# A change to a kernel

A Trainium2 kernel in raw Bass. Each change is traced through the code before it is run; then its result is given, and at the end why.

## The inputs

From the reference program:

~~~python
kernel_name = 'mk_macaron_d1_jaxref_r8_663ae5'
_drawn_inputs = setup_inputs
def setup_inputs(seed: int=0):
    np.random.seed(seed)
    _w = jnp.asarray
    def _L0_attn_setup():
        import jax, jax.numpy as jnp
        import numpy as np
        import math
        DIM_EMB = 128
        DIM_QK = 128
        DIM_V = 128
        NORM_FACT = 1.0 / math.sqrt(DIM_EMB)
        key = jax.random.key(seed)
        k0, k1, k2, k3 = jax.random.split(key, 4)
        x = jax.random.normal(k0, (4, 512, DIM_EMB), dtype=jnp.float32)
        s = 1.0 / math.sqrt(DIM_EMB)
        Wq = jax.random.uniform(k1, (DIM_QK, DIM_EMB), jnp.float32, -s, s)
        Wk = jax.random.uniform(k2, (DIM_QK, DIM_EMB), jnp.float32, -s, s)
        Wv = jax.random.uniform(k3, (DIM_V, DIM_EMB), jnp.float32, -s, s)
        return {'x': x, 'Wq': Wq, 'Wk': Wk, 'Wv': Wv}
    _L0_attn_in = _L0_attn_setup()
    def _L0_ffn_setup():
        import jax, jax.numpy as jnp
        import numpy as np
        TOP_K = 8
        key = jax.random.key(seed)
        ks = jax.random.split(key, 6)
        B, S, D, F, E = (2, 128, 128, 64, 64)
        x = jax.random.normal(ks[0], (B, S, D), dtype=jnp.float32)
        centroids = jax.random.normal(ks[1], (E, D), dtype=jnp.float32) * 0.05
        expert_biases = jnp.zeros((E,), dtype=jnp.float32)
        Ws_up = jax.random.normal(ks[2], (D, F), dtype=jnp.float32) / np.sqrt(D)
        Ws_down = jax.random.normal(ks[3], (F, D), dtype=jnp.float32) / np.sqrt(F)
        W_up = jax.random.normal(ks[4], (E, D, F), dtype=jnp.float32) / np.sqrt(D)
        W_down = jax.random.normal(ks[5], (E, F, D), dtype=jnp.float32) / np.sqrt(F)
        return {'x': x, 'centroids': centroids, 'expert_biases': expert_biases, 'Ws_up': Ws_up, 'Ws_down': Ws_down, 'W_up': W_up, 'W_down': W_down}
    _L0_ffn_in = _L0_ffn_setup()
    _d = {'L0_attn_x': _L0_attn_in['x'], 'L0_attn_Wq': _L0_attn_in['Wq'], 'L0_attn_Wk': _L0_attn_in['Wk'], 'L0_attn_Wv': _L0_attn_in['Wv'], 'L0_ffn_centroids': _L0_ffn_in['centroids'], 'L0_ffn_expert_biases': _L0_ffn_in['expert_biases'], 'L0_ffn_Ws_up': _L0_ffn_in['Ws_up'], 'L0_ffn_Ws_down': _L0_ffn_in['Ws_down'], 'L0_ffn_W_up': _L0_ffn_in['W_up'], 'L0_ffn_W_down': _L0_ffn_in['W_down']}
    _x0 = _d['L0_attn_x']
    _d['L0_attn_x'] = jax.random.normal(jax.random.fold_in(jax.random.key(seed), 1), (1, 2048, 128), dtype=_x0.dtype)
    del _x0
    return _d
def setup_inputs(seed=0):
    import zlib
    import numpy as np
    out = dict(_drawn_inputs(seed))
    spreads = {'L0_ffn_expert_biases': (0.0, 0.1)}
    factors = {}
    for name, (base, spread) in spreads.items():
        noise = np.random.default_rng([zlib.crc32(name.encode()), seed]).standard_normal(out[name].shape)
        drawn = base * np.exp(spread * noise) if base else spread * noise
        out[name] = jnp.asarray(drawn.astype(out[name].dtype))
    for name, factor in factors.items():
        out[name] = (out[name] * factor).astype(out[name].dtype)
    return out
~~~

## The kernel

This version passes the check below. Parts that the changes do not touch are left out, as marked.

~~~python
from contextlib import ExitStack
import concourse.bass as bass
from concourse import mybir
F32 = mybir.dt.float32
F32R = mybir.dt.float32r
ALU = mybir.AluOpType
ACT = mybir.ActivationFunctionType
AX = mybir.AxisListType.X
P = 128
CH = 512
TPC = CH // P
EPS = 1e-5
TOP = 8
LAG = 4
NS, NG, NGP = 3, 3, 5
NB = 5
FIRST_DMA = 5
GAP, EVERY = 12, 8
GT = 2
PRE = 8
LEAD = 2
T_XT, T_AFF = 12, 13
SHARE = (0, 0, 1, 7)
LOWEST = -3.4e38
TINY = 1e-15
def macaron_kernel(nc, x_d, wup_d, wdn_d, wsup_d, wsdn_d, cent_d, bias_d, wq_d, wk_d, wv_d, gates_d, out_d):
    T, D = x_d.shape
    E = cent_d.shape[1]
    F = wsup_d.shape[1]
    assert D == P and 2 * F == P and 2 * E == P and T % CH == 0
    NT = T // P
    NCH = T // CH
    PAIRS = E // 2
    UNITS = PAIRS + 1
    NQ = NT // GT
    GW = GT * P
    KB = T // CH
    NORM = 1.0 / float(D) ** 0.5
    NR = 4
    WP = 8
    PW = E * F // WP
    BY_PE = list(range(1, FIRST_DMA)) + list(range(FIRST_DMA + GAP, UNITS, EVERY))
    BY_DMA = [u for u in range(1, UNITS) if u not in BY_PE]
    ND, NP = len(BY_DMA), len(BY_PE)
    SP = 2
    x_v = x_d.rearrange("(t p) d -> p t d", p=P)
    out_v = out_d.rearrange("(t p) d -> p t d", p=P)
    with ExitStack() as ctx:
        def sb(name, shape, dt=F32, stack=ctx):
            return stack.enter_context(nc.sbuf_tensor(name, shape, dt))
        def sem(name):
            return ctx.enter_context(nc.semaphore(name))
        x = sb("x", [P, NT, D])
        ident = sb("ident", [P, P])
        spread = sb("spread", [P, E], F32R)
        wup = [sb("wup_hi", [P, E * F], F32R), sb("wup_lo", [P, E * F], F32R)]
        wdn = [sb("wdn_hi", [P, PAIRS, D], F32R), sb("wdn_lo", [P, PAIRS, D], F32R)]
        early = ctx.enter_context(ExitStack())
        xnT_b = [sb("xnT_hi_b", [P, 2, CH], F32R, early)]
        xn_b, cwT_b1 = sb("xn_b", [P, TPC, D], F32, early), sb("cwT_b1", [P, CH], F32R, early)
        xnT_b.append(sb("xnT_lo_b", [P, 2, CH], F32R, early))
        biased_b, aff_b = sb("biased_b", [P, TPC, E], F32, early), sb("aff_b", [P, TPC, E], F32, early)
        early.close()
# ... lines 64 to 66 left out
        SM = E + F + 3 * D
# ... lines 68 to 71 left out
        cen = [s[:, 0:E] for s in small]
        wsup = [s[:, E:E + F] for s in small]
        wq, wk, wv = ([s[:, E + F + i * D:E + F + (i + 1) * D] for s in small] for i in range(3))
        cwT_0 = sb("cwT_0", [P, CH], F32R)
        stat = sb("stat", [P, 2, TPC, 6])
        mv = sb("mv", [P, 2, TPC, 2])
        rs = sb("rs", [P, 2, 4, TPC])
        rec = sb("rec", [P, TPC, E])
        sil = sb("sil", [P, TPC, E])
        rest = sb("rest", [P, TPC, E])
        top = sb("top", [P, TPC, TOP])
        wsum = sb("wsum", [P, 2, TPC])
        cw2 = sb("cw2", [P, TPC, 2 * E])
        ffn = ctx.enter_context(ExitStack())
        sel = sb("sel", [P, NP, 2, F], F32R, ffn)
        gates = sb("gates", [E, CH], F32, ffn)
        wide = sb("wide", [P, NB, CH], F32, ffn)
        xnT_a = [sb("xnT_hi_a", [P, 2, CH], F32R, ffn), sb("xnT_lo_a", [P, 2, CH], F32R, ffn)]
        xn_a, cwT_a1 = sb("xn_a", [P, TPC, D], F32, ffn), sb("cwT_a1", [P, CH], F32R, ffn)
        biased_a, aff_a = sb("biased_a", [P, TPC, E], F32, ffn), sb("aff_a", [P, TPC, E], F32, ffn)
        silu = sb("silu", [P, NS, CH], F32, ffn)
        gated = sb("gated", [P, NG, CH], F32, ffn)
        with ExitStack() as first:
            raw = sb("raw", [P, NR, PW], F32, first)
# ... lines 96 to 100 left out
            rawd = sb("rawd", [F, D], F32, first)
        gpart = [sb("gpart_hi", [P, NGP, CH], F32R, ffn), sb("gpart_lo", [P, NGP, CH], F32R, ffn)]
        ffn.close()
        xnT, xn, cwT = [xnT_a, xnT_b], [xn_a, xn_b], [[cwT_0, cwT_a1], [cwT_0, cwT_b1]]
        biased, aff = [biased_a, biased_b], [aff_a, aff_b]
        pT = [sb("pT_hi", [P, 2, NT, GW], F32R), sb("pT_lo", [P, 2, NT, GW], F32R)]
        prow = sb("prow", [P, T])
# ... lines 108 to 111 left out
        oT = sb("oT", [P, GW])
        bank = [ctx.enter_context(nc.psum_tensor(f"bank{i}", [P, CH], F32)) for i in range(4)]
        lrow = ctx.enter_context(nc.psum_tensor("lrow", [P, 4 * CH], F32))
        hid = [lrow[:, 0:CH], lrow[:, CH:2 * CH]]
        gate = [lrow[:, 2 * CH:3 * CH], lrow[:, 3 * CH:4 * CH]]
        yacc = [bank[0], bank[1]]
        mp, mq = bank[2], bank[3]
        tb, ob = [bank[2], bank[3]], [bank[0], bank[1]]
# ... lines 120 to 128 left out
        s_sel = sem("sel_piece_made")
        s_gates, s_gout = sem("gates_copied"), sem("gates_stored")
        s_wide = [sem(f"gates_spread{i}") for i in range(NB)]
        s_hid, s_gate = sem("hidden_ready"), sem("gate_ready")
        s_silu, s_gated = sem("silu_done"), sem("gated_done")
        s_ghi, s_glo, s_glop = sem("gated_hi_done"), sem("gated_lo_done_dve"), sem("gated_lo_done_pool")
        s_down = sem("down_done")
        s_dve = sem("dve_step")
        p_st, p_rs, p_xn, p_xT, p_hi, p_lo = (sem("p_" + n) for n in ("stats", "rstd", "xn", "xT", "hi", "lo"))
        p_aff, p_affs, p_bias, p_max, p_sil, p_top, p_w, p_inv, p_cw, p_cwT, p_cwr = (
            sem("p_" + n) for n in ("aff", "aff_read", "biased", "max", "sil", "top", "w", "inv", "cw", "cwT", "cwT_read"))
# ... lines 140 to 142 left out
        a_l, a_mx, a_exp, a_t, a_thi, a_tlo = (sem("a_" + n) for n in ("logits", "max", "exp", "pT", "pT_hi", "pT_lo"))
        a_o, a_oc, a_oT, a_x = (sem("a_" + n) for n in ("o", "o_copied", "oT", "x"))
# ... lines 145 to 148 left out
        def proj_parts(c, k):
            return [(kT[h][:, c * CH:(c + 1) * CH], qT[h][:, c * CH:(c + 1) * CH],
                     v[h][:, c * TPC:(c + 1) * TPC, :].rearrange("p t d -> p (t d)"))[k] for h in range(2)]
        def pe_unit(R):
            return R // NP * UNITS + BY_PE[R % NP]
        def dma_unit(G):
            return G // ND * UNITS + BY_DMA[G % ND]
        def on_pool(u):
            return u % 2 == 1
        def lows(U, pool):
            units = [u for u in range(UNITS) if on_pool(u) == pool]
            return U // UNITS * len(units) + sum(u <= U % UNITS for u in units)
        def wait_low(eng, U):
            pool = on_pool(U % UNITS)
            eng.wait_ge(s_glop if pool else s_glo, lows(U, pool))
        def flat(t):
            return t[:, :, :].rearrange("p t d -> p (t d)")
        def low_part(eng, U):
            m = P if U % UNITS else F
            eng.wait_ge(s_ghi, U + 1)
            return eng.tensor_tensor(gpart[1][0:m, U % NGP, :], gated[0:m, U % NG, :],
                                     gpart[0][0:m, U % NGP, :].bitcast(F32), ALU.subtract)
        def piece(k, part):
            w = (wup[part], flat(wdn[part]))[k % 2]
            return w[:, (k // 2) * PW:(k // 2 + 1) * PW]
        block = ctx.enter_context(nc.Block())
        @block.sync
        def _(sp):
            def load_x(c):
                sp.dma_start(x[:, c * TPC:(c + 1) * TPC, :], x_v[:, c * TPC:(c + 1) * TPC, :]).then_inc(s_x[c], 16)
            load_x(0)
            for src, lo, n in ((cent_d, 0, E), (wsup_d, E, F), (wq_d, E + F, D),
                               (wk_d, E + F + D, D), (wv_d, E + F + 2 * D, D)):
                sp.dma_start(raws[:, lo:lo + n], src).then_inc(s_small, 16)
            sp.dma_start(rawd[:, :], wsdn_d).then_inc(s_small, 16)
            sp.dma_start(bias[:, :], bias_d.partition_broadcast(P)).then_inc(s_bias, 16)
            def load_piece(k):
                if k >= NR:
                    sp.wait_ge(s_w, k - NR + 1)
                src = (wup_d, wdn_d)[k % 2][:, (k // 2) * PW:(k // 2 + 1) * PW]
                sp.dma_start(raw[:, k % NR, :], src).then_inc(s_raw[k % NR], 16)
            for k in range(PRE + NR):
                if NR <= k < NR + NCH - 1:
                    load_x(k - NR + 1)
                load_piece(k)
            for n in range(2 * NCH):
                sp.wait_ge(s_gates, n + 1)
                sp.dma_start(gates_d[n], gates[:, :]).then_inc(s_gout, 16)
                sp.wait_ge(s_gout, 16 * (n + 1))
                for i, u in enumerate(BY_DMA):
                    G = n * ND + i
                    if n == 0 and NB <= i < NB + 2 * WP - PRE - NR:
                        load_piece(PRE + NR + i - NB)
                    if G >= NB:
                        sp.wait_ge(s_gated, dma_unit(G - NB) + 1)
                    for e in range(2):
                        sp.dma_start(wide[e * F:(e + 1) * F, G % NB, :], gates_d[n, 2 * u - 2 + e, :].partition_broadcast(F)
                                     ).then_inc(s_wide[G % NB], 16)
            for c in range(NCH):
                sp.wait_ge(e_x, NCH + c + 1)
                sp.dma_start(out_v[:, c * TPC:(c + 1) * TPC, :], x[:, c * TPC:(c + 1) * TPC, :]).then_inc(s_out, 16)
            sp.wait_ge(s_out, 16 * NCH)
        @block.gpsimd
        def _(pool):
            steps = [0]
            def link(ins):
                steps[0] += 1
                ins.then_inc(s_pool, 1)
                pool.wait_ge(s_pool, steps[0])
            def rstd(k, n, stats, done):
                pool.wait_ge(stats, n + 1)
                ve, y = (rs[:, k, i, :] for i in range(2))
                link(nc.gpsimd.tensor_scalar(ve, mv[:, k, :, 1], EPS, None, ALU.add))
                nc.gpsimd.tensor_tensor(y, ve, mhalf[:, :], ALU.pow).then_inc(done, 1)
            def piece_lo(k):
                pool.wait_ge(s_whi, k + 1)
                nc.gpsimd.tensor_tensor(piece(k, 1), raw[:, k % NR, :], piece(k, 0).bitcast(F32), ALU.subtract).then_inc(s_w, 1)
            def weights(n):
                pool.wait_ge(p_sil, n + 1)
                pool.wait_ge(p_top, n + 1)
                link(nc.gpsimd.tensor_tensor(rec[:, :, :], rec[:, :, :], sil[:, :, :], ALU.mult))
                nc.gpsimd.tensor_tensor(rec[:, :, :], rec[:, :, :], rest[:, :, :], ALU.mult).then_inc(p_w, 1)
            def normed_weights(n):
                pool.wait_ge(p_inv, n + 1)
                inv = wsum[:, 1, :].unsqueeze(2).to_broadcast([P, TPC, E])
                nc.gpsimd.tensor_tensor(rest[:, :, :].bitcast(F32R), rec[:, :, :], inv, ALU.mult)
                link(nc.gpsimd.tensor_tensor(cw2[:, :, 0:E], rec[:, :, :], inv, ALU.mult))
                nc.gpsimd.tensor_tensor(cw2[:, :, E:2 * E], cw2[:, :, 0:E], rest[:, :, :], ALU.subtract).then_inc(p_cw, 1)
            link(nc.gpsimd.memset(ident[:, :], 0.0))
            nc.gpsimd.affine_select(out=ident[:, :], in_=ident[:, :], compare_op=ALU.not_equal, fill=1.0,
                                    base=0, pattern=[[-1, P]], channel_multiplier=1).then_inc(s_id, 1)
            link(nc.gpsimd.memset(mhalf[:, :], -0.5))
            for f in range(2):
                for c in range(NCH):
# ... lines 243 to 248 left out
                    for u in range(UNITS):
                        if on_pool(u):
                            low_part(nc.gpsimd, n * UNITS + u).then_inc(s_glop, 1)
                        if n == 0 and u % 2 == 0 and PRE + u // 2 < 2 * WP:
                            piece_lo(PRE + u // 2)
                        if c + 1 < NCH:
                            if u == 4:
                                rstd(0, n + 1, p_st, p_rs)
                            if u == 22:
                                weights(n + 1)
                            if u == 25:
                                normed_weights(n + 1)
                        if f == 0 and c and u == 14:
                            rstd(1, c - 1, e_st, e_rs)
# ... lines 263 to 265 left out
        def _(act):
            def silu_unit(u, n):
                U = n * UNITS + u
                m = P if u else F
                act.wait_ge(s_hid, U + 1)
                if U >= NS:
                    act.wait_ge(s_gated, U - NS + 1)
                nc.scalar.activation(silu[0:m, U % NS, :], hid[U % 2][0:m, :], ACT.Silu).then_inc(s_silu, 1)
            def hi_unit(u, n):
                U = n * UNITS + u
                m = P if u else F
                act.wait_ge(s_gated, U + 1)
                if U >= NGP:
                    act.wait_ge(s_down, U - NGP + 1)
                nc.scalar.copy(gpart[0][0:m, U % NGP, :], gated[0:m, U % NG, :]).then_inc(s_ghi, 1)
            def pro_hi(n):
                act.wait_ge(p_xT, n + 1)
                nc.scalar.copy(xnT[n // NCH][0][:, n % 2, :], mp[:, :]).then_inc(p_hi, 1)
            def pro_sil(n):
                act.wait_ge(p_affs, n + 1)
                nc.scalar.activation(sil[:, :, :], aff[n // NCH][:, :, :], ACT.Silu).then_inc(p_sil, 1)
            def pro_cwT(n):
                act.wait_ge(p_cwT, n + 1)
                nc.scalar.copy(cwT[n // NCH][n % 2][:, :], mp[:, :]).then_inc(p_cwr, 1)
                if n:
                    act.wait_ge(s_gout, 16 * n)
                nc.scalar.copy(gates[:, :], mp[0:E, :]).then_inc(s_gates, 1)
            def epi_y(n):
                act.wait_ge(s_down, (n + 1) * UNITS)
                if n:
                    act.wait_ge(e_yT, n)
                nc.scalar.mul(yT[:, :], yacc[n % 2][:, :], 0.5).then_inc(e_y, 1)
            def epi_hi(c):
                act.wait_ge(e_xT, c + 1)
                nc.scalar.copy(x2T[0][:, :], mq[:, :]).then_inc(e_hi, 1)
            def epi_proj_hi(c, k):
                act.wait_ge(e_pr, 3 * c + k + 1)
                nc.scalar.copy(proj_parts(c, k)[0], proj_bank(c, k)).then_inc(e_prhi, 1)
            def piece_hi(k):
                act.wait_ge(s_raw[k % NR], 16 * (k // NR + 1))
                nc.scalar.copy(piece(k, 0), raw[:, k % NR, :]).then_inc(s_whi, 1)
            def make_sel(k):
                run = FIRST_DMA - 1
                at, src = ((slice(0, run), slice(0, run)), (slice(run, NP), slice(BY_PE[run] - 1, PAIRS, EVERY)))[k]
                cols = spread[:, :].bitcast(F32).rearrange("p (i e) -> p i e", e=2)[:, src, :]
                nc.scalar.copy(sel[:, at, :, :], cols.unsqueeze(3).to_broadcast([P, at.stop - at.start, 2, F])).then_inc(s_sel, 1)
            act.wait_ge(s_small, 16 * 6)
            nc.scalar.copy(small[0][:, :], raws[:, :]).then_inc(s_wh, 1)
            nc.scalar.copy(wsdn[0][:, :], rawd[:, :]).then_inc(s_wh, 1)
            act.wait_ge(s_spread, 1)
            make_sel(0)
            for f in range(2):
                for c in range(NCH):
                    n = f * NCH + c
                    if c == 0:
                        if f == 0:
# ... lines 322 to 327 left out
                                piece_hi(k)
                            for u in range(LEAD):
                                silu_unit(u, n)
                            for k in range(1, SP):
                                make_sel(k)
                            pro_cwT(n)
                    for u in range(UNITS):
                        if c or u >= LEAD:
# ... lines 336 to 338 left out
                        if u or c:
                            hi_unit(*((u - 1, n) if u else (UNITS - 1, n - 1)))
                        if c + 1 < NCH:
                            if u == 12:
                                pro_hi(n + 1)
                            if u == 18:
                                pro_sil(n + 1)
                            if u == 31:
                                pro_cwT(n + 1)
                        if c:
                            if u == 5:
# ... lines 350 to 364 left out
                if f == 0:
# ... lines 366 to 378 left out
                    def o_copy(g):
                        act.wait_ge(a_o, g + 1)
                        if g:
                            act.wait_ge(a_oT, g)
                        nc.scalar.copy(oT[:, :], ob[g % 2][:, 0:GW]).then_inc(a_oc, 1)
# ... lines 384 to 397 left out
                            epi_proj_hi(NCH - 1, 2)
                    pro_sil(NCH)
                    o_copy(NQ - 2)
                    for k in range(SP):
                        make_sel(k)
                    o_copy(NQ - 1)
                    for u in range(LEAD):
                        silu_unit(u, NCH)
                    pro_cwT(NCH)
        @block.vector
        def _(dve):
            steps = [0]
            def link(ins):
                steps[0] += 1
                ins.then_inc(s_dve, 1)
                dve.wait_ge(s_dve, steps[0])
            def gate_unit(u, n):
                U = n * UNITS + u
                dve.wait_ge(s_silu, U + 1)
                if U >= NG:
                    dve.wait_ge(s_ghi, U - NG + 1)
                    wait_low(dve, U - NG)
                if u == 0:
                    nc.vector.tensor_copy(gated[0:F, U % NG, :], silu[0:F, U % NS, :]).then_inc(s_gated, 1)
                    return
                if u in BY_DMA:
                    G = n * ND + BY_DMA.index(u)
                    dve.wait_ge(s_wide[G % NB], 32 * (G // NB + 1))
                    g = wide[:, G % NB, :]
                else:
                    R = n * NP + BY_PE.index(u)
                    dve.wait_ge(s_gate, R + 1)
                    g = gate[R % 2]
                nc.vector.tensor_tensor(gated[:, U % NG, :], silu[:, U % NS, :], g, ALU.mult).then_inc(s_gated, 1)
            def lo_unit(u, n):
                if not on_pool(u):
                    low_part(nc.vector, n * UNITS + u).then_inc(s_glo, 1)
            def raw_stats(k, c, tiles):
                for i in tiles:
                    ins = nc.vector.bn_stats(stat[:, k, i, :], x[:, c * TPC + i, :])
                return ins
            def stats(k, c, done, tiles=range(TPC)):
                link(raw_stats(k, c, tiles))
                for i in range(TPC):
                    ins = nc.vector.bn_aggr(mv[:, k, i, :], stat[:, k, i, :])
                ins.then_inc(done, 1)
            def normed(k, n, c, dst, ready, done, tiles=range(TPC)):
                if 0 in tiles:
                    dve.wait_ge(ready, n + 1)
                    ve, y, t, r = (rs[:, k, i, :] for i in range(4))
                    link(nc.vector.tensor_tensor(t, y, ve, ALU.mult))
                    link(nc.vector.scalar_tensor_tensor(out=t, in0=t, scalar=-0.5, in1=y, op0=ALU.mult, op1=ALU.mult))
                    link(nc.vector.scalar_tensor_tensor(out=r, in0=t, scalar=1.5, in1=y, op0=ALU.add, op1=ALU.mult))
                for i in tiles:
                    nc.vector.tensor_scalar(dst[:, i, :], x[:, c * TPC + i, :], mv[:, k, i, 0:1],
                                            rs[:, k, 3, i:i + 1], ALU.subtract, ALU.mult).then_inc(done, 1)
            def pro_lo(n):
                dve.wait_ge(p_hi, n + 1)
                hi, lo = (a[:, n % 2, :] for a in xnT[n // NCH])
                nc.vector.tensor_tensor(lo, mp[:, :], hi.bitcast(F32), ALU.subtract).then_inc(p_lo, 1)
            def bc(ap):
                return ap.unsqueeze(1).to_broadcast([P, TPC, E])
            def pro_aff(n, step):
                f = n // NCH
                ps = mp[:, 0:TPC * E].rearrange("p (t e) -> p t e", e=E)
                if step == 0:
                    dve.wait_ge(p_aff, n + 1)
                    link(nc.vector.tensor_scalar(rec[:, :, :], ps, 0.0, 2 * TINY, ALU.is_ge, ALU.mult))
                    nc.vector.scalar_tensor_tensor(out=aff[f][:, :, :], in0=ps, scalar=TINY, in1=rec[:, :, :],
                                                   op0=ALU.subtract, op1=ALU.add).then_inc(p_affs, 1)
                else:
                    nc.vector.tensor_tensor(biased[f][:, :, :], ps, bc(bias[:, :]), ALU.add).then_inc(p_bias, 1)
            def pro_top(n, step):
                b = biased[n // NCH]
                if step == 0:
                    dve.wait_ge(p_affs, n + 1)
                    nc.vector.reciprocal(rec[:, :, :], aff[n // NCH][:, :, :])
                if step == 1:
                    dve.wait_ge(p_bias, n + 1)
                    for i in range(TPC):
                        ins = nc.vector.max(top[:, i, :], b[:, i, :])
                    ins.then_inc(p_max, 1)
                if step == 2:
                    dve.wait_ge(p_max, n + 1)
                    for i in range(TPC):
                        ins = nc.vector.match_replace(rest[:, i, :], top[:, i, :], b[:, i, :], LOWEST)
                    link(ins)
                    nc.vector.tensor_tensor(rest[:, :, :], rest[:, :, :], b[:, :, :], ALU.not_equal).then_inc(p_top, 1)
# ... lines 486 to 496 left out
            def pro_sum(n):
                dve.wait_ge(p_w, n + 1)
                link(nc.vector.tensor_reduce(wsum[:, 0, :], rec[:, :, :], AX, ALU.add))
                link(nc.vector.tensor_scalar(wsum[:, 0, :], wsum[:, 0, :], 1e-8, None, ALU.add))
                nc.vector.reciprocal(wsum[:, 1, :], wsum[:, 0, :]).then_inc(p_inv, 1)
# ... lines 502 to 505 left out
            def epi_lo(c):
                dve.wait_ge(e_hi, c + 1)
                nc.vector.tensor_tensor(x2T[1][:, :], mq[:, :], x2T[0][:, :].bitcast(F32), ALU.subtract).then_inc(e_lo, 1)
# ... lines 509 to 512 left out
            def epi_stats(c):
                dve.wait_ge(e_x, c + 1)
                stats(1, c, e_st)
            def max_bank(t, j):
                dve.wait_ge(a_l, KB * t + j + 1)
                return nc.vector.reduce_max(pmax[:, j:j + 1], lrow[:, j * CH:(j + 1) * CH], AX)
# ... lines 519 to 526 left out
            for f in range(2):
                for c in range(NCH):
# ... lines 529 to 543 left out
                    for u in range(UNITS):
# ... lines 545 to 547 left out
                        if c + 1 < NCH:
# ... lines 549 to 551 left out
                                raw_stats(0, c + 1, (0, 1))
                            if u == 2:
                                stats(0, c + 1, p_st, (2, 3))
                            if u == 6:
                                normed(0, n + 1, c + 1, xn[f], p_rs, p_xn, (0, 1))
                            if u == 8:
                                normed(0, n + 1, c + 1, xn[f], p_rs, p_xn, (2, 3))
                            if u == 12:
                                pro_lo(n + 1)
                            if u == 15:
                                pro_aff(n + 1, 0)
                            if u == 16:
                                pro_aff(n + 1, 1)
                            if u == 18:
                                pro_top(n + 1, 0)
                            if u == 20:
                                pro_top(n + 1, 1)
                            if u == 22:
                                pro_top(n + 1, 2)
                            if u == 24:
                                pro_sum(n + 1)
                        if c:
                            if u == 9:
# ... lines 575 to 603 left out
                if f == 0:
# ... lines 605 to 651 left out
                    add_o(NQ - 1)
                    dve.wait_ge(a_x, NQ)
        @block.tensor
        def _(pe):
            def product(out, a, b):
                nc.tensor.matmul(out, a[0], b[1], start=True, stop=False)
                nc.tensor.matmul(out, a[1], b[0], start=False, stop=False)
                return nc.tensor.matmul(out, a[0], b[0], start=False, stop=True)
            def up(u, n):
                U = n * UNITS + u
                if n == 0 and u and (u - 1) % (PAIRS // WP) == 0:
                    pe.wait_ge(s_w, 2 * ((u - 1) // (PAIRS // WP)) + 1)
                if U >= 2:
                    pe.wait_ge(s_silu, U - 1)
                w = [a[:, (u - 1) * P:u * P] for a in wup] if u else wsup
                product(hid[U % 2][0:P if u else F, :], w, [a[:, n % 2, :] for a in xnT[n // NCH]]).then_inc(s_hid, 1)
            def spread_gate(u, n):
                if u in BY_PE:
                    i = BY_PE.index(u)
                    R = n * NP + i
                    if R >= 2:
                        pe.wait_ge(s_gated, pe_unit(R - 2) + 1)
                    if n % NCH == 0 and i in (0, FIRST_DMA - 1):
                        pe.wait_ge(s_sel, n // NCH * SP + (1 if i == 0 else 2))
                    one = sel[:, i, :, :].rearrange("p e f -> p (e f)")
                    nc.tensor.matmul(gate[R % 2], one, cwT[n // NCH][n % 2][:, :], start=True, stop=True).then_inc(s_gate, 1)
            def down(u, n):
                U = n * UNITS + u
                m = P if u else F
                if n == 0 and u and (u - 1) % (PAIRS // WP) == 0:
                    pe.wait_ge(s_w, 2 * ((u - 1) // (PAIRS // WP)) + 2)
                if u == 0 and n % NCH >= 2:
                    pe.wait_ge(e_y, n - 1)
                wait_low(pe, U)
                w = [a[:, u - 1, :] for a in wdn] if u else [a[:, :] for a in wsdn]
                g = [a[0:m, U % NGP, :] for a in gpart]
                y = yacc[n % 2][:, :]
                nc.tensor.matmul(y, w[0], g[1], start=(u == 0), stop=False)
                nc.tensor.matmul(y, w[1], g[0], start=False, stop=False)
                nc.tensor.matmul(y, w[0], g[0], start=False, stop=(u == UNITS - 1)).then_inc(s_down, 1)
            def turn(src, ps, done):
                for i in range(TPC):
                    ins = nc.tensor.transpose(ps[:, i * P:(i + 1) * P], src[:, i * P:(i + 1) * P], ident[:, :])
                ins.then_inc(done, 1)
            def turn_tiles(src, ps, ready, n, done):
# ... lines 697 to 699 left out
                ins.then_inc(done, 1)
            def pro_xT(n):
                if n:
                    pe.wait_ge(s_gates, n)
                turn_tiles(xn[n // NCH], mp, p_xn, n, p_xT)
            def pro_aff(n):
                pe.wait_ge(p_lo, n + 1)
                for i in range(TPC):
                    ins = product(mp[:, i * E:(i + 1) * E], [a[:, n % 2, i * P:(i + 1) * P] for a in xnT[n // NCH]], cen)
                ins.then_inc(p_aff, 1)
            def pro_cw(n):
                pe.wait_ge(p_cw, n + 1)
                turn(flat(cw2), mp, p_cwT)
            def epi_yT(n):
                pe.wait_ge(e_y, n + 1)
                if 0 < n <= NCH:
                    pe.wait_ge(e_prlo, 3 * n - 2 if n == NCH - 1 else 3 * n)
                elif n:
                    pe.wait_ge(e_x, n)
                turn(yT, mq, e_yT)
            def epi_xT(c):
                turn_tiles(xn2, mq, e_xn, c, e_xT)
# ... lines 722 to 739 left out
            for f in range(2):
                for c in range(NCH):
# ... lines 742 to 746 left out
                        for u in range(LEAD):
                            up(u, n)
                        pro_cw(n)
                    pe.wait_ge(p_cwr, n + 1)
                    for u in range(UNITS):
                        if c or u >= LEAD:
                            up(u, n)
# ... lines 754 to 756 left out
                        elif c:
                            down(UNITS - LAG + u, n - 1)
                        if c + 1 < NCH:
                            if u == 11:
                                pro_xT(n + 1)
                            if u == 14:
                                pro_aff(n + 1)
                            if u == 30:
                                pro_cw(n + 1)
                        if c:
                            if u == 8:
# ... lines 768 to 853 left out
def kernel(L0_attn_x, L0_attn_Wq, L0_attn_Wk, L0_attn_Wv, L0_ffn_centroids, L0_ffn_expert_biases,
# ... lines 855 to 861 left out
    e, _, f = w_up.shape
# ... lines 863 to 876 left out
    args = [nc.dram_tensor("in_" + n, a.shape, mybir.dt.from_np(a.dtype), kind="ExternalInput").ap() for n, a in arrays.items()]
    gates = nc.dram_tensor("gates_dram", (2 * (b * s // CH), e, CH), F32, kind="Internal").ap()
    out = nc.dram_tensor("out_dram", (b * s, d), F32, kind="ExternalOutput").ap()
# ... lines 880 to 883 left out
~~~

## The check

Each version is built for the chip and then run in the instruction-level simulator with its race detector on. The run must end, and the outputs must be finite and agree with the reference within bounds. A version can fail by a data race, a semaphore race, a deadlock, NaN or inf, wrong values, a read of memory that it has not written, or a refusal by the build. The simulator fills memory that was never written with NaN and refuses most reads of bytes that still belong to an earlier tile.

## Change 1, to the kernel above

~~~diff
--- before.py
+++ after.py
@@ -1,3 +1,4 @@
+import itertools
 from contextlib import ExitStack
 import concourse.bass as bass
 from concourse import mybir
@@ -12,10 +13,11 @@
 EPS = 1e-5
 TOP = 8
 LAG = 4
-NS, NG, NGP = 3, 3, 5
-NB = 5
-FIRST_DMA = 5
-GAP, EVERY = 12, 8
+NG, NGP = 3, 5
+NH = 4
+NB = 6
+EARLY = 4
+STORE = 30
 GT = 2
 PRE = 8
 LEAD = 2
@@ -39,10 +41,6 @@
     NR = 4
     WP = 8
     PW = E * F // WP
-    BY_PE = list(range(1, FIRST_DMA)) + list(range(FIRST_DMA + GAP, UNITS, EVERY))
-    BY_DMA = [u for u in range(1, UNITS) if u not in BY_PE]
-    ND, NP = len(BY_DMA), len(BY_PE)
-    SP = 2
     x_v = x_d.rearrange("(t p) d -> p t d", p=P)
     out_v = out_d.rearrange("(t p) d -> p t d", p=P)
     with ExitStack() as ctx:
@@ -57,7 +55,7 @@
         wdn = [sb("wdn_hi", [P, PAIRS, D], F32R), sb("wdn_lo", [P, PAIRS, D], F32R)]
         early = ctx.enter_context(ExitStack())
         xnT_b = [sb("xnT_hi_b", [P, 2, CH], F32R, early)]
-        xn_b, cwT_b1 = sb("xn_b", [P, TPC, D], F32, early), sb("cwT_b1", [P, CH], F32R, early)
+        xn_b, _ = sb("xn_b", [P, TPC, D], F32, early), sb("gap_b", [P, CH], F32, early)
         xnT_b.append(sb("xnT_lo_b", [P, 2, CH], F32R, early))
         biased_b, aff_b = sb("biased_b", [P, TPC, E], F32, early), sb("aff_b", [P, TPC, E], F32, early)
         early.close()
@@ -72,7 +70,7 @@
         cen = [s[:, 0:E] for s in small]
         wsup = [s[:, E:E + F] for s in small]
         wq, wk, wv = ([s[:, E + F + i * D:E + F + (i + 1) * D] for s in small] for i in range(3))
-        cwT_0 = sb("cwT_0", [P, CH], F32R)
+        cwT = sb("cwT", [P, CH], F32R)
         stat = sb("stat", [P, 2, TPC, 6])
         mv = sb("mv", [P, 2, TPC, 2])
         rs = sb("rs", [P, 2, 4, TPC])
@@ -83,13 +81,12 @@
         wsum = sb("wsum", [P, 2, TPC])
         cw2 = sb("cw2", [P, TPC, 2 * E])
         ffn = ctx.enter_context(ExitStack())
-        sel = sb("sel", [P, NP, 2, F], F32R, ffn)
+        sel = sb("sel", [P, EARLY, 2, F], F32R, ffn)
         gates = sb("gates", [E, CH], F32, ffn)
         wide = sb("wide", [P, NB, CH], F32, ffn)
         xnT_a = [sb("xnT_hi_a", [P, 2, CH], F32R, ffn), sb("xnT_lo_a", [P, 2, CH], F32R, ffn)]
-        xn_a, cwT_a1 = sb("xn_a", [P, TPC, D], F32, ffn), sb("cwT_a1", [P, CH], F32R, ffn)
+        xn_a = sb("xn_a", [P, TPC, D], F32, ffn)
         biased_a, aff_a = sb("biased_a", [P, TPC, E], F32, ffn), sb("aff_a", [P, TPC, E], F32, ffn)
-        silu = sb("silu", [P, NS, CH], F32, ffn)
         gated = sb("gated", [P, NG, CH], F32, ffn)
         with ExitStack() as first:
             raw = sb("raw", [P, NR, PW], F32, first)
@@ -101,7 +98,7 @@
             rawd = sb("rawd", [F, D], F32, first)
         gpart = [sb("gpart_hi", [P, NGP, CH], F32R, ffn), sb("gpart_lo", [P, NGP, CH], F32R, ffn)]
         ffn.close()
-        xnT, xn, cwT = [xnT_a, xnT_b], [xn_a, xn_b], [[cwT_0, cwT_a1], [cwT_0, cwT_b1]]
+        xnT, xn = [xnT_a, xnT_b], [xn_a, xn_b]
         biased, aff = [biased_a, biased_b], [aff_a, aff_b]
         pT = [sb("pT_hi", [P, 2, NT, GW], F32R), sb("pT_lo", [P, 2, NT, GW], F32R)]
         prow = sb("prow", [P, T])
@@ -112,8 +109,8 @@
         oT = sb("oT", [P, GW])
         bank = [ctx.enter_context(nc.psum_tensor(f"bank{i}", [P, CH], F32)) for i in range(4)]
         lrow = ctx.enter_context(nc.psum_tensor("lrow", [P, 4 * CH], F32))
-        hid = [lrow[:, 0:CH], lrow[:, CH:2 * CH]]
-        gate = [lrow[:, 2 * CH:3 * CH], lrow[:, 3 * CH:4 * CH]]
+        hid = [lrow[:, i * CH:(i + 1) * CH] for i in range(NH)]
+        gate = [bank[3][:, :], bank[1][:, :]]
         yacc = [bank[0], bank[1]]
         mp, mq = bank[2], bank[3]
         tb, ob = [bank[2], bank[3]], [bank[0], bank[1]]
@@ -149,12 +146,19 @@
         def proj_parts(c, k):
             return [(kT[h][:, c * CH:(c + 1) * CH], qT[h][:, c * CH:(c + 1) * CH],
                      v[h][:, c * TPC:(c + 1) * TPC, :].rearrange("p t d -> p (t d)"))[k] for h in range(2)]
-        def pe_unit(R):
-            return R // NP * UNITS + BY_PE[R % NP]
-        def dma_unit(G):
-            return G // ND * UNITS + BY_DMA[G % ND]
+        def early_unit(u, n):
+            return n % NCH == 0 and 1 <= u <= EARLY
+        def nth_gated(u, n):
+            return n * PAIRS + u
+        def nth_spread(u, n):
+            return n // NCH * EARLY + u - 1
+        def landed(u, n):
+            slot, last = (nth_gated(u, n) - 1) % NB, nth_gated(u, n) - 1
+            return sum(not early_unit(w % PAIRS + 1, w // PAIRS) for w in range(slot, last + 1, NB))
+        def slot_of(u, n):
+            return (nth_gated(u, n) - 1) % NB
         def on_pool(u):
-            return u % 2 == 1
+            return u % 3 != 0
         def lows(U, pool):
             units = [u for u in range(UNITS) if on_pool(u) == pool]
             return U // UNITS * len(units) + sum(u <= U % UNITS for u in units)
@@ -163,11 +167,20 @@
             eng.wait_ge(s_glop if pool else s_glo, lows(U, pool))
         def flat(t):
             return t[:, :, :].rearrange("p t d -> p (t d)")
+        def gated_at(U):
+            if on_pool(U % UNITS):
+                return gated[:, (lows(U, True) - 1) % NG, :]
+            return hid[U % NH]
         def low_part(eng, U):
             m = P if U % UNITS else F
             eng.wait_ge(s_ghi, U + 1)
-            return eng.tensor_tensor(gpart[1][0:m, U % NGP, :], gated[0:m, U % NG, :],
+            return eng.tensor_tensor(gpart[1][0:m, U % NGP, :], gated_at(U)[0:m, :],
                                      gpart[0][0:m, U % NGP, :].bitcast(F32), ALU.subtract)
+        def wait_hid_free(eng, U):
+            if on_pool(U % UNITS):
+                eng.wait_ge(s_gated, nth_gated(U % UNITS, U // UNITS))
+            else:
+                wait_low(eng, U)
         def piece(k, part):
             w = (wup[part], flat(wdn[part]))[k % 2]
             return w[:, (k // 2) * PW:(k // 2 + 1) * PW]
@@ -191,19 +204,29 @@
                 if NR <= k < NR + NCH - 1:
                     load_x(k - NR + 1)
                 load_piece(k)
-            for n in range(2 * NCH):
+            def store_gates(n):
                 sp.wait_ge(s_gates, n + 1)
                 sp.dma_start(gates_d[n], gates[:, :]).then_inc(s_gout, 16)
+            pieces = iter(range(PRE + NR, 2 * WP))
+            for n in range(2 * NCH):
+                if n % NCH == 0:
+                    store_gates(n)
                 sp.wait_ge(s_gout, 16 * (n + 1))
-                for i, u in enumerate(BY_DMA):
-                    G = n * ND + i
-                    if n == 0 and NB <= i < NB + 2 * WP - PRE - NR:
-                        load_piece(PRE + NR + i - NB)
-                    if G >= NB:
-                        sp.wait_ge(s_gated, dma_unit(G - NB) + 1)
+                for u in range(1, UNITS):
+                    if early_unit(u, n):
+                        continue
+                    w = nth_gated(u, n)
+                    if n == 0 and w > NB + EARLY:
+                        for k in itertools.islice(pieces, 1):
+                            load_piece(k)
+                    if u == STORE and n % NCH != NCH - 1:
+                        store_gates(n + 1)
+                    if w > NB:
+                        sp.wait_ge(s_gated, w - NB)
                     for e in range(2):
-                        sp.dma_start(wide[e * F:(e + 1) * F, G % NB, :], gates_d[n, 2 * u - 2 + e, :].partition_broadcast(F)
-                                     ).then_inc(s_wide[G % NB], 16)
+                        sp.dma_start(wide[e * F:(e + 1) * F, slot_of(u, n), :],
+                                     gates_d[n, 2 * u - 2 + e, :].partition_broadcast(F)
+                                     ).then_inc(s_wide[slot_of(u, n)], 16)
             for c in range(NCH):
                 sp.wait_ge(e_x, NCH + c + 1)
                 sp.dma_start(out_v[:, c * TPC:(c + 1) * TPC, :], x[:, c * TPC:(c + 1) * TPC, :]).then_inc(s_out, 16)
@@ -231,9 +254,7 @@
             def normed_weights(n):
                 pool.wait_ge(p_inv, n + 1)
                 inv = wsum[:, 1, :].unsqueeze(2).to_broadcast([P, TPC, E])
-                nc.gpsimd.tensor_tensor(rest[:, :, :].bitcast(F32R), rec[:, :, :], inv, ALU.mult)
-                link(nc.gpsimd.tensor_tensor(cw2[:, :, 0:E], rec[:, :, :], inv, ALU.mult))
-                nc.gpsimd.tensor_tensor(cw2[:, :, E:2 * E], cw2[:, :, 0:E], rest[:, :, :], ALU.subtract).then_inc(p_cw, 1)
+                nc.gpsimd.tensor_tensor(cw2[:, :, 0:E], rec[:, :, :], inv, ALU.mult).then_inc(p_cw, 1)
             link(nc.gpsimd.memset(ident[:, :], 0.0))
             nc.gpsimd.affine_select(out=ident[:, :], in_=ident[:, :], compare_op=ALU.not_equal, fill=1.0,
                                     base=0, pattern=[[-1, P]], channel_multiplier=1).then_inc(s_id, 1)
@@ -252,11 +273,11 @@
                         if n == 0 and u % 2 == 0 and PRE + u // 2 < 2 * WP:
                             piece_lo(PRE + u // 2)
                         if c + 1 < NCH:
-                            if u == 4:
+                            if u == 3:
                                 rstd(0, n + 1, p_st, p_rs)
-                            if u == 22:
+                            if u == 18:
                                 weights(n + 1)
-                            if u == 25:
+                            if u == 21:
                                 normed_weights(n + 1)
                         if f == 0 and c and u == 14:
                             rstd(1, c - 1, e_st, e_rs)
@@ -268,16 +289,22 @@
                 U = n * UNITS + u
                 m = P if u else F
                 act.wait_ge(s_hid, U + 1)
-                if U >= NS:
-                    act.wait_ge(s_gated, U - NS + 1)
-                nc.scalar.activation(silu[0:m, U % NS, :], hid[U % 2][0:m, :], ACT.Silu).then_inc(s_silu, 1)
+                dst = hid[U % NH]
+                if early_unit(u, n):
+                    if nth_gated(u, n) > NB:
+                        act.wait_ge(s_gated, nth_gated(u, n) - NB)
+                    dst = wide[:, slot_of(u, n), :]
+                nc.scalar.activation(dst[0:m, :], hid[U % NH][0:m, :], ACT.Silu).then_inc(s_silu, 1)
             def hi_unit(u, n):
                 U = n * UNITS + u
                 m = P if u else F
-                act.wait_ge(s_gated, U + 1)
+                if u:
+                    act.wait_ge(s_gated, nth_gated(u, n))
+                else:
+                    act.wait_ge(s_silu, U + 1)
                 if U >= NGP:
                     act.wait_ge(s_down, U - NGP + 1)
-                nc.scalar.copy(gpart[0][0:m, U % NGP, :], gated[0:m, U % NG, :]).then_inc(s_ghi, 1)
+                nc.scalar.copy(gpart[0][0:m, U % NGP, :], gated_at(U)[0:m, :]).then_inc(s_ghi, 1)
             def pro_hi(n):
                 act.wait_ge(p_xT, n + 1)
                 nc.scalar.copy(xnT[n // NCH][0][:, n % 2, :], mp[:, :]).then_inc(p_hi, 1)
@@ -286,7 +313,8 @@
                 nc.scalar.activation(sil[:, :, :], aff[n // NCH][:, :, :], ACT.Silu).then_inc(p_sil, 1)
             def pro_cwT(n):
                 act.wait_ge(p_cwT, n + 1)
-                nc.scalar.copy(cwT[n // NCH][n % 2][:, :], mp[:, :]).then_inc(p_cwr, 1)
+                if n % NCH == 0:
+                    nc.scalar.copy(cwT[:, :], mp[:, :]).then_inc(p_cwr, 1)
                 if n:
                     act.wait_ge(s_gout, 16 * n)
                 nc.scalar.copy(gates[:, :], mp[0:E, :]).then_inc(s_gates, 1)
@@ -304,16 +332,14 @@
             def piece_hi(k):
                 act.wait_ge(s_raw[k % NR], 16 * (k // NR + 1))
                 nc.scalar.copy(piece(k, 0), raw[:, k % NR, :]).then_inc(s_whi, 1)
-            def make_sel(k):
-                run = FIRST_DMA - 1
-                at, src = ((slice(0, run), slice(0, run)), (slice(run, NP), slice(BY_PE[run] - 1, PAIRS, EVERY)))[k]
-                cols = spread[:, :].bitcast(F32).rearrange("p (i e) -> p i e", e=2)[:, src, :]
-                nc.scalar.copy(sel[:, at, :, :], cols.unsqueeze(3).to_broadcast([P, at.stop - at.start, 2, F])).then_inc(s_sel, 1)
+            def make_sel():
+                cols = spread[:, 0:2 * EARLY].bitcast(F32).rearrange("p (i e) -> p i e", e=2)
+                nc.scalar.copy(sel[:, :, :, :], cols.unsqueeze(3).to_broadcast([P, EARLY, 2, F])).then_inc(s_sel, 1)
             act.wait_ge(s_small, 16 * 6)
             nc.scalar.copy(small[0][:, :], raws[:, :]).then_inc(s_wh, 1)
             nc.scalar.copy(wsdn[0][:, :], rawd[:, :]).then_inc(s_wh, 1)
             act.wait_ge(s_spread, 1)
-            make_sel(0)
+            make_sel()
             for f in range(2):
                 for c in range(NCH):
                     n = f * NCH + c
@@ -328,8 +354,6 @@
                                 piece_hi(k)
                             for u in range(LEAD):
                                 silu_unit(u, n)
-                            for k in range(1, SP):
-                                make_sel(k)
                             pro_cwT(n)
                     for u in range(UNITS):
                         if c or u >= LEAD:
@@ -339,11 +363,11 @@
                         if u or c:
                             hi_unit(*((u - 1, n) if u else (UNITS - 1, n - 1)))
                         if c + 1 < NCH:
-                            if u == 12:
+                            if u == 9:
                                 pro_hi(n + 1)
-                            if u == 18:
+                            if u == 15:
                                 pro_sil(n + 1)
-                            if u == 31:
+                            if u == 25:
                                 pro_cwT(n + 1)
                         if c:
                             if u == 5:
@@ -398,8 +422,7 @@
                             epi_proj_hi(NCH - 1, 2)
                     pro_sil(NCH)
                     o_copy(NQ - 2)
-                    for k in range(SP):
-                        make_sel(k)
+                    make_sel()
                     o_copy(NQ - 1)
                     for u in range(LEAD):
                         silu_unit(u, NCH)
@@ -413,22 +436,19 @@
                 dve.wait_ge(s_dve, steps[0])
             def gate_unit(u, n):
                 U = n * UNITS + u
+                if u == 0:
+                    return
                 dve.wait_ge(s_silu, U + 1)
-                if U >= NG:
-                    dve.wait_ge(s_ghi, U - NG + 1)
-                    wait_low(dve, U - NG)
-                if u == 0:
-                    nc.vector.tensor_copy(gated[0:F, U % NG, :], silu[0:F, U % NS, :]).then_inc(s_gated, 1)
-                    return
-                if u in BY_DMA:
-                    G = n * ND + BY_DMA.index(u)
-                    dve.wait_ge(s_wide[G % NB], 32 * (G // NB + 1))
-                    g = wide[:, G % NB, :]
+                if on_pool(u) and lows(U, True) > NG:
+                    dve.wait_ge(s_glop, lows(U, True) - NG)
+                g = wide[:, slot_of(u, n), :]
+                if early_unit(u, n):
+                    dve.wait_ge(s_gate, nth_spread(u, n) + 1)
+                    a, b = g, gate[u % 2]
                 else:
-                    R = n * NP + BY_PE.index(u)
-                    dve.wait_ge(s_gate, R + 1)
-                    g = gate[R % 2]
-                nc.vector.tensor_tensor(gated[:, U % NG, :], silu[:, U % NS, :], g, ALU.mult).then_inc(s_gated, 1)
+                    dve.wait_ge(s_wide[slot_of(u, n)], 32 * landed(u, n))
+                    a, b = hid[U % NH], g
+                nc.vector.tensor_tensor(gated_at(U), a, b, ALU.mult).then_inc(s_gated, 1)
             def lo_unit(u, n):
                 if not on_pool(u):
                     low_part(nc.vector, n * UNITS + u).then_inc(s_glo, 1)
@@ -552,23 +572,23 @@
                                 raw_stats(0, c + 1, (0, 1))
                             if u == 2:
                                 stats(0, c + 1, p_st, (2, 3))
+                            if u == 5:
+                                normed(0, n + 1, c + 1, xn[f], p_rs, p_xn, (0, 1))
                             if u == 6:
-                                normed(0, n + 1, c + 1, xn[f], p_rs, p_xn, (0, 1))
-                            if u == 8:
                                 normed(0, n + 1, c + 1, xn[f], p_rs, p_xn, (2, 3))
+                            if u == 9:
+                                pro_lo(n + 1)
                             if u == 12:
-                                pro_lo(n + 1)
+                                pro_aff(n + 1, 0)
+                            if u == 13:
+                                pro_aff(n + 1, 1)
+                            if u == 14:
+                                pro_top(n + 1, 0)
                             if u == 15:
-                                pro_aff(n + 1, 0)
-                            if u == 16:
-                                pro_aff(n + 1, 1)
-                            if u == 18:
-                                pro_top(n + 1, 0)
+                                pro_top(n + 1, 1)
+                            if u == 17:
+                                pro_top(n + 1, 2)
                             if u == 20:
-                                pro_top(n + 1, 1)
-                            if u == 22:
-                                pro_top(n + 1, 2)
-                            if u == 24:
                                 pro_sum(n + 1)
                         if c:
                             if u == 9:
@@ -661,20 +681,22 @@
                 U = n * UNITS + u
                 if n == 0 and u and (u - 1) % (PAIRS // WP) == 0:
                     pe.wait_ge(s_w, 2 * ((u - 1) // (PAIRS // WP)) + 1)
-                if U >= 2:
-                    pe.wait_ge(s_silu, U - 1)
+                if U >= NH:
+                    wait_hid_free(pe, U - NH)
                 w = [a[:, (u - 1) * P:u * P] for a in wup] if u else wsup
-                product(hid[U % 2][0:P if u else F, :], w, [a[:, n % 2, :] for a in xnT[n // NCH]]).then_inc(s_hid, 1)
+                product(hid[U % NH][0:P if u else F, :], w, [a[:, n % 2, :] for a in xnT[n // NCH]]).then_inc(s_hid, 1)
             def spread_gate(u, n):
-                if u in BY_PE:
-                    i = BY_PE.index(u)
-                    R = n * NP + i
-                    if R >= 2:
-                        pe.wait_ge(s_gated, pe_unit(R - 2) + 1)
-                    if n % NCH == 0 and i in (0, FIRST_DMA - 1):
-                        pe.wait_ge(s_sel, n // NCH * SP + (1 if i == 0 else 2))
-                    one = sel[:, i, :, :].rearrange("p e f -> p (e f)")
-                    nc.tensor.matmul(gate[R % 2], one, cwT[n // NCH][n % 2][:, :], start=True, stop=True).then_inc(s_gate, 1)
+                if early_unit(u, n):
+                    if u > 2:
+                        pe.wait_ge(s_gated, nth_gated(u - 2, n))
+                    if u == 1:
+                        pe.wait_ge(s_sel, n // NCH + 1)
+                        if n:
+                            pe.wait_ge(a_tlo, 4 * NT)
+                    if u == 2 and n:
+                        pe.wait_ge(a_x, NQ)
+                    one = sel[:, u - 1, :, :].rearrange("p e f -> p (e f)")
+                    nc.tensor.matmul(gate[u % 2], one, cwT[:, :], start=True, stop=True).then_inc(s_gate, 1)
             def down(u, n):
                 U = n * UNITS + u
                 m = P if u else F
@@ -709,7 +731,12 @@
                 ins.then_inc(p_aff, 1)
             def pro_cw(n):
                 pe.wait_ge(p_cw, n + 1)
-                turn(flat(cw2), mp, p_cwT)
+                if n % NCH == 0:
+                    turn(flat(cw2), mp, p_cwT)
+                else:
+                    for i in range(TPC):
+                        ins = nc.tensor.transpose(mp[0:E, i * P:(i + 1) * P], cw2[:, i, 0:E], ident[:, :])
+                    ins.then_inc(p_cwT, 1)
             def epi_yT(n):
                 pe.wait_ge(e_y, n + 1)
                 if 0 < n <= NCH:
@@ -747,7 +774,8 @@
                         for u in range(LEAD):
                             up(u, n)
                         pro_cw(n)
-                    pe.wait_ge(p_cwr, n + 1)
+                    if c == 0:
+                        pe.wait_ge(p_cwr, f + 1)
                     for u in range(UNITS):
                         if c or u >= LEAD:
                             up(u, n)
@@ -757,11 +785,11 @@
                         elif c:
                             down(UNITS - LAG + u, n - 1)
                         if c + 1 < NCH:
+                            if u == 8:
+                                pro_xT(n + 1)
                             if u == 11:
-                                pro_xT(n + 1)
-                            if u == 14:
                                 pro_aff(n + 1)
-                            if u == 30:
+                            if u == 24:
                                 pro_cw(n + 1)
                         if c:
                             if u == 8:
~~~

### Trace

1. The diff, in its order.
- Constants: NH=4, NB=6, EARLY=4, STORE=30; BY_PE, BY_DMA and SP go.
- Buffers: `gap_b` replaces `cwT_b1`; `cwT` is single; `sel` has 4 units; `cwT_a1` and `silu` go.
- PSUM: `hid` takes all four `lrow` banks; `gate = [bank[3][:, :], bank[1][:, :]]`.
- Helpers: `early_unit`, `nth_gated`, `nth_spread`, `landed`, `slot_of`, `gated_at`, `wait_hid_free`; `on_pool` is `u % 3 != 0`.
- Sync: stores gates ahead at unit 30; new piece and slot waits.
- Pool: `normed_weights` writes only cw2[0:E]; steps move earlier.
- Act: silu in place or into `wide`; one `make_sel`; `cwT` copied only for n%4==0.
- DVE: product goes to `gated` or back into `hid`; prologue steps move.
- PE: hid release, spread waits, half transposes, earlier steps.

2. Space. As far as printed, `ffn` was sel 3 + gates 2 + wide 10 + xnT 8 + xn 2 + cwT 2 + biased/aff 2 + silu 6 + gated 6 + gpart 20 = 61 KiB. As far as printed, it is now 2+2+12+8+2+2+6+20 = 54 KiB. It lies under pT, which is 64 KiB, so the sum shrinks. `gap_b` keeps the old early offsets.

3. Do four hid banks release correctly? T=2048 gives NCH=4, and UNITS=33. `up(4,0)` waits for unit 0: `wait_low`, s_glo>=1. Unit 0 is read by Act's hi copy, then by DVE's low part, which waits s_ghi. `up(5,0)` waits s_gated>=1: the silu of unit 1 has left hid[1] before that gate. `up(7,0)` waits for unit 3 through s_glo>=2. Unit 32 of n=0 is a pool unit (32%3=2); U=36 waits s_gated>=32. Each bank's last reader is covered.

4. The new operands. Ordinary product: hid in PSUM, wide in SBUF. Early product: wide in SBUF, gate in PSUM. Each has one PSUM tensor input, within the Trainium skill's page "PSUM — Partial Sum Buffer"; outputs into hid are fp32. Pool's low part takes units with u%3!=0, whose `gated_at` is SBUF, so Pool never touches PSUM.

5. The gated slots. Pool units number 22 per chunk. Unit 5 is the fourth, slot 0, and waits s_glop>=1; U=34 (unit 1, n=1) is the 23rd, slot 1, and waits 20, the last user of that slot. The low part follows the hi copy, so both readers are done.

6. The wide slots. n=0 units 1 to 4 use slots 0 to 3 from Act; units 5 and 6 use slots 4 and 5 by DMA. Unit 7 uses slot 0, Sync waits s_gated>=1, and `landed` is 1, so 32. Unit 11 has slot 4, landed 2, 64. At n=4 unit 1 is w=129, slot 2; Act waits s_gated>=123, the previous user. Its later DMA user w=135 waits 129. No two generations of one semaphore overlap, since a slot is refilled only after its gate waited for it.

7. Can Sync stall? store_gates(n+1) at unit 30 needs Act's step 25, which needs PE's step 24 and Pool's step 21. Loads through unit 29 are already issued, so these steps can run. Pieces 12 to 15 are issued at units 11 to 14, behind at most s_gated>=7 for the last; Pool wants them at steps 8, 10, 12 and 14. Gates 1 to 7 do not need those pieces. No cycle.

8. The moved prologue: stats DVE 2, rstd Pool 3, xn DVE 5 and 6, PE 8, hi Act 9, lo DVE 9, PE 11, aff DVE 12, sil Act 15, top DVE 17, weights Pool 18, sum DVE 20, Pool 21, PE 24, Act 25. Each step waits for an earlier or equal step whose issuer reaches it first.

9. Is cw2[E:2E] written? `turn(flat(cw2), ...)` at n=0 and n=4 reads it, and the printed Pool writer is gone. `first_weights` and `inverse` are left out, so who writes the low half is not shown. For other chunks only cw2[:, i, 0:E] is read, into mp[0:E], and only gates are copied from there. This stays a doubt, not a finding.

10. At n=4, does memory under pT become free? make_sel follows o_copy(6), and sel is 2 KiB in pT_hi slot 0, last used by group 6. wide ends at exactly 16 KiB, the end of slot 0. gated and gpart are written after Act's o_copy(7), hence after the group-7 product. Closed by Act's `wait_ge(a_o, g + 1)`.

11. Which gate bank does each early unit take at n=4? `gate[u % 2]` gives u=1 gate[1], which is bank1, and u=2 gate[0], which is bank3. The waits are: u=1, `a_tlo >= 4 * NT`; u=2, `a_x >= NQ`. Attention uses `tb` = bank2, bank3 for the turned probabilities and `ob` = bank0, bank1 for the output. a_tlo speaks of tb, and a_x of the output added to x. So the wait suited to bank3 stands before the write to bank1, and the one suited to bank1 stands a unit later.

12. Is bank1 still in use? The last group, g=7, has ob[1] = bank1. Act's o_copy reads only its columns 0:GW, which leaves the other half free. turn_o and add_o are left out; the layout suggests the turned output lies in that other half, read by `add_o(NQ-1)`. Act's o_copy(7) precedes pro_cwT(4), so p_cwr>=2 covers Act's read. The DVE read is covered by nothing printed: s_sel and p_cwr come from Act, and a_tlo precedes the group-7 product. add_o(7) is DVE's last work of f=0, and the first printed PE wait implying it is a_x at u=2. PE then writes bank1 at u=1 with DVE's read possibly open.

13. At n=0 the same banks are harmless: bank1's first yacc use is n=1 and mq's is the epilogue of c=1, both after the gates of units 3 and 4 have been read.

14. Weighing. The hid, gated and wide rings close, as do space and the moved steps. The open places are the low half of cw2, whose writer is not shown, and the crossed waits of step 11. The second is in the changed lines and would appear as an unordered bank1 write against the last add_o read. It rests on where turn_o puts its result, so it is probable and not certain. The forecast is a data race, with a pass the main alternative.

Verdict before the run: it fails with a data race (chance of passing: 46 in 100).

### Result

The version failed with a data race.

~~~text
PsumBankConflict: PSUM bank conflict (core 0): PE WRITE(bank1) and the earlier DVE READ(bank1) both use PSUM bank 1, partitions 0-31, and nothing orders them: the earlier instruction is DVE instruction #609 and engine PE is only synchronized with DVE instructions through #599.
Prior Instruction I-4438 : DVE TensorScalarPtr out=[dt.float32@x_set+1920:[[2048, 128], [1, 128]]] in=[dt.float32@bank1_set+384:[[512, 128], [1, 128]], dt.float32@pinv_set+6:[[8, 128], [1, 1]], dt.float32@x_set+1920:[[2048, 128], [1, 128]]] op0=AluOpType.mult reverse0=False op1=AluOpType.add reverse1=False apply_transpose=False is_tensor_scalar_addr=False is_scalar_tensor_tensor=True is_tensor_tensor_scan=False negate_second_output=False  update:S[a_x]++1
Current Instruction I-7599 :  PE Matmult wait:S[a_pT_lo]>=64 out=[dt.float32@bank1_set:[[512, 128], [1, 512]]] in=[dt.float32r@cwT_set:[[512, 128], [1, 512]], dt.float32r@sel_set:[[512, 128], [1, 128]]] start_tensor_calc=True stop_tensor_calc=True tile_size=(128, 128) tile_position=(0, 0)  update:S[gate_ready]++1
~~~

## Trying a fix

Steps 11 and 12 found this: I-7599 is unit 1's spread into bank1, waiting only a_pT_lo >= 64, while I-4438 is DVE's last add_o read, updating a_x. Exchanging the two waits orders every bank1 write after that read and keeps both earlier waits before bank3.

~~~diff
--- before.py
+++ after.py
@@ -693,7 +693,7 @@
                         pe.wait_ge(s_sel, n // NCH + 1)
                         if n:
-                            pe.wait_ge(a_tlo, 4 * NT)
+                            pe.wait_ge(a_x, NQ)
                     if u == 2 and n:
-                        pe.wait_ge(a_x, NQ)
+                        pe.wait_ge(a_tlo, 4 * NT)
                     one = sel[:, u - 1, :, :].rearrange("p e f -> p (e f)")
                     nc.tensor.matmul(gate[u % 2], one, cwT[:, :], start=True, stop=True).then_inc(s_gate, 1)
~~~

PE now passes a_x >= NQ before writing bank1; bank3 is still written after both waits. Counts and space stay the same. DVE's last add_o likely needs nothing that PE issues after this wait, so no new cycle is expected. What remains open is code the run had not reached: later chunks of the second pass, and the left-out writer of cw2's low half. A pass is more likely than another fault. Chance of passing: 80 in 100.

The patched version passed the check.

The run confirms that `pe.wait_ge(a_x, NQ)` before unit 1 closes the conflict; the patched version was not run on a chip. It cures the fault and keeps the change. Exchanging the two entries of `gate` would be another place. "every bank1 write" is too wide: first-pass writes come earlier. "code the run had not reached" misfits `cw2`: both full turns preceded I-7599. "waiting only a_pT_lo >= 64" leaves out the waits for `s_sel` and `p_cwr` that PE also passes; both are raised by Act, and neither covers DVE's read.

## Why change 1 failed

The deciding rule is in the message and in the Trainium skill's page "PSUM — Partial Sum Buffer": accesses of two engines to one bank and quadrant must be ordered. The kernel before the change kept `gate` in `lrow`, away from the attention output. That page reports error 1004 and wrong reads, and here the bytes overlap too, so a chip would be exposed to harm (not run).

The trace in hindsight. Steps 11 and 12 decided it and hold. Step 12's "the layout suggests the turned output lies in that other half" was a guess about the left-out turn_o and add_o; the message confirms it with bank1_set+384, inside columns 256 to 511. Step 11's reading of what a_tlo guards also leaned on left-out lines, and the patched version does not test it, since unit 2 reaches bank3 behind both waits. Step 2's "so the sum shrinks" holds for `ffn` alone: `ffn` is smaller than `pT`, `prow` and `oT` together both before and after, so the total does not shrink by it. Nothing turned on this. Step 9's doubt about the low half of `cw2` is settled for the checker: the patched version has the same `turn(flat(cw2), mp, p_cwT)` and passes.

To carry over. When a change moves a PSUM ring onto banks that another phase used, write down for each first use the bank its index selects and the last access, read or write, that each other engine makes to that bank in the earlier phase, and check that the waits before that use cover those accesses, directly or through a chain.
